# A change to a kernel

A Trainium2 kernel in raw Bass. Each change is traced through the code before it is run; then its result is given, and at the end why.

## The inputs

From the reference program:

~~~python
kernel_name = 'mk_flamingo_gated_d2_seqx_r4_17af46'
~~~

The reference program's inputs, by name, type and shape:

~~~text
x: float32 [8, 256, 512]
ctx_2048: float32 [8, 256, 512]
fside_S2_0: float32 [256]
mask_Bx1x2048_fk1: float32 [8, 1, 512]
g_xattn: float32 [2]
g_ffn: float32 [2]
L0_xattn_Wq: float32 [256, 256]
L0_xattn_bq: float32 [256]
L0_xattn_Wk: float32 [256, 256]
L0_xattn_bk: float32 [256]
L0_xattn_Wv: float32 [256, 256]
L0_xattn_bv: float32 [256]
L0_ffn_w_gate: float32 [2048, 512]
L0_ffn_w_up: float32 [2048, 512]
L0_ffn_w_down: float32 [512, 2048]
L1_xattn_k: float32 [32, 512]
L1_ffn_w_fc: float32 [2048, 512]
L1_ffn_w_proj: float32 [512, 2048]
~~~

## The kernel

This version passes the check below. Parts that the changes do not touch are left out, as marked.

~~~python
from contextlib import ExitStack
import concourse.bass as bass
from concourse import mybir
F32 = mybir.dt.float32
BF16 = mybir.dt.bfloat16
ALU = mybir.AluOpType
ACT = mybir.ActivationFunctionType
AX = mybir.AxisListType
P = 128
B = 8
C = 256
L = 512
# ... lines 13 to 16 left out
UH = 8
# ... lines 18 to 24 left out
BLOCKS = len(Q_PART)
MASK_ROW = BLOCKS * HD
MAX_ROW = MASK_ROW + BLOCKS
# ... lines 28 to 69 left out
        core.x_loaded = [sem(f"x_loaded{i}") for i in range(4)]
# ... lines 71 to 116 left out
def phase_project(core, ctx, A):
    nc, X = core.nc, core.X
    with ExitStack() as free:
# ... lines 120 to 161 left out
        with nc.Block() as block:
# ... lines 163 to 217 left out
            def _(act):
# ... lines 219 to 228 left out
                def pair(i, first):
                    for p in range(2):
# ... lines 231 to 238 left out
                        elif not first:
# ... lines 240 to 281 left out
            def _(dve):
# ... lines 283 to 304 left out
                def pair(i, first, last):
                    for p in range(2):
# ... lines 307 to 311 left out
                        for s in range(2):
# ... lines 313 to 320 left out
                            if s == 0 and not (last and p):
# ... lines 322 to 338 left out
                        elif not first:
# ... lines 340 to 349 left out
                dve.wait_ge(w_step, 1)
                nc.vector.tensor_scalar(core.w_scale, rw_tmp[:], QEPS, None, ALU.add).then_inc(w_step, 1)
                dve.wait_ge(w_step, 2)
                nc.vector.reciprocal(core.w_recip, core.w_scale).then_inc(w_step, 1)
def phase_attention(core, ctx, A):
    nc, X = core.nc, core.X
    DW = UH * L // P
    with ExitStack() as free:
        def sb(name, shape, dt):
            return free.enter_context(nc.sbuf_tensor(name, shape, dt))
        def sem(name):
            return ctx.enter_context(nc.semaphore(name))
        Q = sb("q_stack", [P, 4, UH, L], BF16)
        K = sb("k_stack", [P, 4, UH, L], BF16)
        V = sb("v_all", [P, 2, LT, HEADS, HD + 1], F32)
        mb = sb("mb_b", [P, 2, L], F32)
        pr = sb("probs", [P, 2, 4, L], F32)
        mneg = sb("mneg", [P, 2, LT, UH], F32)
        mm16 = sb("mm16", [P, 2, LT, 2 * UH], BF16)
        mrow = sb("mrow", [2 * UH, L], BF16)
        odd = sb("odd_heads", [P, 2, L], F32)
        den = sb("den", [P, 2, DW], F32)
        inv = sb("inv", [P, 2, DW], F32)
        inv_all = sb("inv_all", [P, 2, L], F32)
        num = sb("num", [P, 2, L], F32)
        S = free.enter_context(nc.psum_tensor("ps_s", [P, 4, L], F32))
        M = free.enter_context(nc.psum_tensor("ps_m", [P, 3, L], F32))
        O = free.enter_context(nc.psum_tensor("ps_o", [P, L], F32))
        RT = M[:, 2, :].bitcast(BF16)
        wc = sb("w_sweep2", [P, 2, 3, L], F32)
        wc_loaded = [sem(f"wc2_loaded{n}") for n in range(2)]
        w_rounded, w_clipped, w_ternary = sem("w_rounded"), sem("w_clipped"), sem("w_ternary")
        gate_ready, o_cleared = sem("gated_mask"), sem("o_cleared")
        zeroed = [sem(f"zeroed{i}") for i in range(4)]
        qk_loaded = [sem(f"qk_loaded{i}") for i in range(4)]
        v_loaded = [sem(f"v_loaded{i}") for i in range(2)]
        m_placed = [sem(f"m_placed{i}") for i in range(2)]
        max_mm, max_red = sem("max_mm"), sem("max_red")
        m_parts, m_split, m_turned, mrow_ready = sem("m_parts"), sem("m_split"), sem("m_turned"), sem("mrow_ready")
        scores_done, exp_done, pv_step, u_ready = (sem(n) for n in ("scores_done", "exp_done", "pv_step", "u_ready"))
        den_out, den_placed, num_placed, inv_out, all_placed = ([sem(n + str(i)) for i in range(2)] for n in (
            "den_out", "den_placed", "num_placed", "inv_out", "all_placed"))
        inv_ready, w_ready, att_ready, x_updated = (sem(n) for n in ("inv_ready", "w_ready", "att_ready", "x_updated"))
        STEPS = 2 * LT
        TILES = UH * LT
        EACH = TILES // STEPS
        HALF = TILES // 2
        STATS_STEP, DEN_STEP, TURN_STEP = 2, 4, 4
        TURN_SLOT = EACH * (TURN_STEP + 1)
        LOADS = 16 * (2 * BLOCKS + 2)
        def tiles(k, more, more2):
            js = range(EACH * k, EACH * (k + 1))
            return [(1, HALF + j, j) if j < HALF else (2, j - HALF, j) for j in js if (more, more2)[j // HALF]]
        def bank(j):
            return (j if j < TURN_SLOT else j + 1) % 3
        def over_batches(eng, batch):
            batch(0, 0, True, False)
            with eng.Fori(0, (B - 2) // 2) as i:
                batch(2 * i + 1, 1, False, False)
                batch(2 * i + 2, 0, False, False)
            batch(B - 1, 1, False, True)
        with nc.Block() as block:
            @block.sync
            def _(sp):
                def load_unit(b, slot, h, fresh=False):
                    for blk in range(BLOCKS):
                        for dst, src, part in ((Q, core.q_parts, Q_PART[blk]), (K, core.k_parts, K_PART[blk])):
                            s = src[bass.ds(b, 1), part, h * P:(h + 1) * P, :]
                            sp.dma_start(dst[blk * HD:(blk + 1) * HD, slot],
                                         s.rearrange("a (h d) l -> d (a h) l", d=HD)).then_inc(qk_loaded[slot], 16)
                    if fresh:
                        sp.wait_ge(zeroed[slot], 2)
                    for dst, src in ((Q, core.mask_q), (K, core.mask_k)):
                        s = src[bass.ds(b, 1)].rearrange("a r l -> r a l").to_broadcast([EXTRA, UH, L])
                        sp.dma_start(dst[MASK_ROW:MASK_ROW + EXTRA, slot], s).then_inc(qk_loaded[slot], 16)
                def load_batch(b, par):
                    sp.dma_start(V[:, par].rearrange("p a h d -> p (a h d)"),
                                 core.v_rows[bass.ds(b, 1)].rearrange("a p n -> p (a n)")).then_inc(v_loaded[par], 16)
                    sp.dma_start(mb[:, par, :], A["mask"][bass.ds(b, 1), 0, :].to_broadcast([P, L]))\
                        .then_inc(v_loaded[par], 16)
# ... lines 430 to 446 stand in the diff
                    sp.dma_start(rows[0], num[HD:P:32, h, :]).then_inc(den_out[h], 16)
                    sp.dma_start(rows[1], odd[HD:P:32, h, :]).then_inc(den_out[h], 16)
                    sp.wait_ge(den_out[h], 32 * (b + 1))
                    sp.dma_start(den[:, h, :], core.den_rows[h].rearrange("q (s n) -> (q s) n", n=DW))\
                        .then_inc(den_placed[h], 16)
                    for g in range(4):
                        sp.dma_start(num[32 * g + HD:32 * g + 32, h, :], odd[32 * g:32 * g + HD, h, :])\
                            .then_inc(num_placed[h], 16)
                def store_inv(u, h):
                    sp.wait_ge(inv_ready, u + 1)
                    sp.dma_start(core.inv_rows[h].rearrange("q (s n) -> (q s) n", n=DW), inv[:, h, :])\
                        .then_inc(inv_out[h], 16)
                def spread_inv(h, b):
                    sp.wait_ge(inv_out[h], 16 * (b + 1))
                    sp.dma_start(inv_all[:, h, :], core.inv_rows[h].unsqueeze(1).to_broadcast([UH, HD, L]))\
                        .then_inc(all_placed[h], 16)
                def batch(b, par, first, last):
                    for h in range(2):
                        u = 2 * b + h
                        if not last:
                            if not first:
                                sp.wait_ge(scores_done, 2 * STEPS * (u - 1))
                            load_unit(b + 1, 2 * (1 - par) + h, h)
                        if not (first and h == 0):
                            gather_den(u - 1, 1 - h, b + h - 1)
                        if h == 1 and not last:
                            if not first:
                                sp.wait_ge(pv_step, 2 * STEPS * b)
                                sp.wait_ge(w_ready, 2 * b)
# ... lines 476 to 485 stand in the diff
                            sp.wait_ge(w_ternary, 3 * u)
                            load_weights(u + 1, 1 - h)
                    if last:
                        gather_den(u, h, b)
                        store_inv(u, h)
                        spread_inv(h, b)
                over_batches(sp, batch)
            @block.gpsimd
            def _(pool):
                for slot in (1, 3):
                    nc.gpsimd.memset(Q[96:P, slot], 0.0).then_inc(zeroed[slot], 1)
                    nc.gpsimd.memset(K[96:P, slot], 0.0).then_inc(zeroed[slot], 1)
                pool.wait_ge(zeroed[1], 2)
                pool.wait_ge(zeroed[3], 2)
                def batch(b, par, first, last):
                    for h in range(2):
                        u = 2 * b + h
                        if not (first and h == 0):
                            normalise(u - 1, 1 - h, 1 - par if h == 0 else par, b + h - 1)
                        if h == 0:
                            pool.wait_ge(v_loaded[par], batch_loads(b, par))
                            nc.gpsimd.tensor_tensor(mb[:, par, :], mb[:, par, :],
                                                    core.tanh_g[:, 0:1].to_broadcast([P, L]), ALU.mult)\
                                .then_inc(gate_ready, 1)
                            pool.wait_ge(gate_ready, b + 1)
                        weights(u, h)
                    if last:
                        normalise(u, h, par, b)
                def normalise(u, h, par, b):
                    pool.wait_ge(all_placed[h], 16 * (b + 1))
                    nc.gpsimd.tensor_tensor(inv_all[:, h, :], inv_all[:, h, :], mb[:, par, :], ALU.mult)\
                        .then_inc(w_ready, 1)
                    pool.wait_ge(w_ready, u + 1)
                    pool.wait_ge(num_placed[h], 64 * (b + 1))
                    nc.gpsimd.tensor_tensor(num[:, h, :], num[:, h, :], inv_all[:, h, :], ALU.mult)\
                        .then_inc(att_ready, 1)
                    pool.wait_ge(att_ready, u + 1)
                    xt = X[:, u:u + 1, :]
                    nc.gpsimd.tensor_tensor(xt, xt, num[:, h:h + 1, :], ALU.add).then_inc(x_updated, 1)
                def weights(u, h):
                    for m in range(3):
                        pool.wait_ge(w_rounded, 3 * u + m + 1)
                        nc.gpsimd.tensor_scalar(wc[:, h, m, :], wc[:, h, m, :], MAGIC + 1.0, MAGIC - 1.0,
                                                ALU.min, ALU.max).then_inc(w_clipped, 1)
                    for m in range(3):
                        pool.wait_ge(w_clipped, 3 * u + m + 1)
                        nc.gpsimd.tensor_scalar(core.w3[:, m].rearrange("p a b -> p (a b)")[:, u * L:(u + 1) * L],
                                                wc[:, h, m, :], MAGIC, None, ALU.subtract).then_inc(w_ternary, 1)
                for b in range(B):
                    batch(b, b % 2, b == 0, b == B - 1)
            @block.scalar
            def _(act):
                def rows_of_max(v, h, before):
                    act.wait_ge(m_turned, v + 1)
# ... lines 540 to 546 stand in the diff
                        if G:
                            act.wait_ge(num_placed[h], 64 * bu)
                        else:
                            act.wait_ge(x_updated, u - 1)
                    nc.scalar.activation((odd if G else num)[:, h, :], O[:], ACT.Copy).then_inc(u_ready, 1)
                def batch(b, par, first, last):
                    for h in range(2):
                        u = 2 * b + h
                        for k in range(STEPS):
                            n = STEPS * u + k
                            for slot in range(2):
                                act.wait_ge(scores_done, 2 * n + slot + 1)
                                if not (first and h == 0 and k < 2):
                                    act.wait_ge(pv_step, n - 1)
                                nc.scalar.activation(pr[:, k % 2, 2 * slot:2 * slot + 2, :],
                                                     S[:, 2 * slot:2 * slot + 2, :], ACT.Exp).then_inc(exp_done, 1)
                                if slot == 0 and k == 0 and not (first and h == 0):
                                    evacuate(u - 1, 1 - h, 1, b + h - 1)
                                if slot == 0 and k == LT:
# ... lines 566 to 571 stand in the diff
                                nc.scalar.activation(wc[:, h, k - 1, :], wc[:, h, k - 1, :], ACT.Identity,
                                                     bias=core.magic, scale=core.w_recip[:, k - 1:k])\
                                    .then_inc(w_rounded, 1)
                    if last:
                        evacuate(u, h, 1, b)
                over_batches(act, batch)
            @block.tensor
            def _(pe):
                def max_tile(v, slot, tile, j):
                    hd, tc = tile // LT, tile % LT
                    n = TILES * v + tile
                    if j == TURN_SLOT + 2:
                        pe.wait_ge(mrow_ready, v)
                    elif TURN_SLOT <= j < TURN_SLOT + 2:
                        pe.wait_ge(max_red, n - 1)
                    elif not (same(v, 0) and tile < 3):
                        pe.wait_ge(max_red, n - 2)
                    nc.tensor.matmul(M[:, bank(j), :], Q[:, slot, hd, tc * P:(tc + 1) * P], K[:, slot, hd, :],
                                     start=True, stop=True).then_inc(max_mm, 1)
                def turn_max(v, h, more):
                    pe.wait_ge(m_split, v + 1)
                    if more:
                        pe.wait_ge(max_red, TILES * v + HALF + TURN_SLOT - 2)
                    for tc in range(LT):
                        mm = nc.tensor.transpose(RT[0:2 * UH, tc * P:(tc + 1) * P], mm16[:, h, tc, :],
                                                 core.ident16[:])
                    mm.then_inc(m_turned, 1)
                def scores(u, slot4, k, pair, first):
                    n = STEPS * u + k
                    if k == 0 and not first:
                        pe.wait_ge(exp_done, 2 * n)
                    elif k > 0:
                        pe.wait_ge(exp_done, 2 * n + pair - 1)
                    for g in (2 * pair, 2 * pair + 1):
                        hd = 2 * g + k // LT
                        mm = nc.tensor.matmul(S[:, g, :], K[:, slot4, hd, (k % LT) * P:(k % LT + 1) * P],
                                              Q[:, slot4, hd, :], start=True, stop=True)
                    mm.then_inc(scores_done, 1)
                def pv(u, par, h, k):
                    G, sc = k // LT, k % LT
                    pe.wait_ge(exp_done, 2 * (STEPS * u + k) + 2)
                    if sc == 0:
                        pe.wait_ge(u_ready, 2 * u + G)
                    for g in range(4):
                        mm = nc.tensor.matmul(O[32 * g:32 * g + HD + 1, :], V[:, par, sc, h * UH + 2 * g + G, :],
                                              pr[:, k % 2, g, :], start=(sc == 0), stop=(sc == LT - 1))
                    mm.then_inc(pv_step, 1)
                pe.wait_ge(qk_loaded[0], LOADS)
                for tile in range(HALF):
                    max_tile(0, 0, tile, HALF + tile)
                for tile in range(HALF, TILES):
                    max_tile(0, 0, tile, tile - HALF)
                pe.wait_ge(qk_loaded[1], LOADS)
                for tile in range(HALF):
                    max_tile(1, 1, tile, HALF + tile)
                    if HALF + tile == TURN_SLOT - 1:
                        pe.wait_ge(o_cleared, 1)
                        turn_max(0, 0, True)
                def batch(b, par, first, last):
                    for h in range(2):
                        u = 2 * b + h
                        start = first and h == 0
                        more = not (last and h == 1)
                        slot4 = 2 * par + h
                        pe.wait_ge(m_placed[h], 16 * (b + 1))
                        for k in range(STEPS):
                            ts = tiles(k, more, not last)
                            def maxima(some):
                                for ahead, tile, j in some:
                                    if j == HALF:
                                        pe.wait_ge(qk_loaded[(slot4 + 2) % 4], slot_loads(b + 1, 1 - par))
                                    max_tile(u + ahead, (slot4 + ahead) % 4, tile, j)
                            scores(u, slot4, k, 0, start)
                            maxima(ts[0:1])
                            scores(u, slot4, k, 1, start)
                            maxima(ts[1:2])
                            if k == 0:
                                if not start:
                                    pv(u - 1, par if h else 1 - par, 1 - h, STEPS - 1)
                                if h == 0:
# ... lines 652 to 655 left out
                            if k == TURN_STEP and more:
                                turn_max(u + 1, 1 - h, not last)
                    if last:
# ... lines 659 to 661 left out
            def _(dve):
# ... lines 663 to 681 left out
                for slot in (0, 2):
                    nc.vector.memset(Q[96:P, slot], 0.0).then_inc(zeroed[slot], 1)
                    nc.vector.memset(K[96:P, slot], 0.0).then_inc(zeroed[slot], 1)
# ... lines 685 to 692 left out
                def batch(b, par, first, last):
                    for h in range(2):
                        u = 2 * b + h
                        start = first and h == 0
                        more = not (last and h == 1)
                        for k in range(STEPS):
                            if k == TURN_STEP and more:
                                split_max(u + 1, 1 - h, start)
                            for ahead, tile, j in tiles(k, more, not last):
# ... lines 702 to 706 left out
                    if last:
# ... lines 708 to 728 left out
def phase_bitlinear(core, ctx, A):
    nc, X = core.nc, core.X
    with ExitStack() as free:
# ... lines 732 to 762 left out
        with nc.Block() as block:
            @block.sync
            def _(sp):
                def tile(t, par, first, last):
# ... lines 767 to 774 left out
            def _(pe):
# ... lines 776 to 801 left out
                def tile(t, par, first, last):
                    pe.wait_ge(xT_ready, t + 1)
                    for c in range(NCH):
# ... lines 805 to 813 left out
                        if c == 2 and not last:
# ... lines 815 to 817 left out
                    if last:
# ... lines 819 to 823 left out
            def _(act):
# ... lines 825 to 847 left out
                def tile(t, par, first, last):
                    for c in range(NCH):
# ... lines 850 to 858 left out
                        if c == 2 and not last:
# ... lines 860 to 864 left out
                    if last:
# ... lines 866 to 871 left out
            def _(dve):
# ... lines 873 to 920 left out
                def tile(t, par, first, last):
# ... lines 922 to 926 left out
                    for c in range(NCH):
# ... lines 928 to 934 left out
                        if c == 0 and not last:
# ... lines 936 to 951 left out
                    if last:
# ... lines 953 to 957 left out
            def _(pool):
                def tile(t, par, first, last):
# ... lines 960 to 1195 left out
def phase_fp8_layer(core, ctx, A, out):
# ... lines 1197 to 1200 left out
    NP = HT // 2
# ... lines 1202 to 1204 left out
    with ExitStack() as free:
# ... lines 1206 to 1253 left out
        with nc.Block() as block:
# ... lines 1255 to 1371 left out
            def _(dve):
# ... lines 1373 to 1403 left out
                last = mx[:, NP - 1:NP]
                nc.vector.tensor_reduce(last, flat(F(NP - 1)), AX.X, ALU.max).then_inc(mx_part, 1)
                dve.wait_ge(mx_part, XP + NP)
                nc.vector.tensor_scalar(last, last, col(C1), None, ALU.mult).then_inc(mx_part, 1)
# ... lines 1408 to 1442 left out
    core = Core()
    core.nc = nc
    core.q_parts = nc.dram_tensor("q_parts", (B, 3, C, L), BF16, kind="Internal").ap()
    core.k_parts = nc.dram_tensor("k_parts", (B, 3, C, L), BF16, kind="Internal").ap()
    core.v_rows = nc.dram_tensor("v_rows", (B, P, LT * HEADS * (HD + 1)), F32, kind="Internal").ap()
    core.den_rows = nc.dram_tensor("den_rows", (2, UH, L), F32, kind="Internal").ap()
    core.inv_rows = nc.dram_tensor("inv_rows", (2, UH, L), F32, kind="Internal").ap()
    core.mask_q = nc.dram_tensor("mask_q", (B, EXTRA, L), BF16, kind="Internal").ap()
    core.mask_k = nc.dram_tensor("mask_k", (B, EXTRA, L), BF16, kind="Internal").ap()
# ... lines 1452 to 1454 left out
        core.X = sb("X", [P, ROWT, L], F32)
        core.mean = sb("mean", [P, ROWT], F32)
        core.rstd = sb("rstd", [P, ROWT], F32)
        core.gates = sb("gates", [P, 4], F32)
        core.tanh_g = sb("tanh_g", [P, 4], F32)
        core.ident = sb("ident_sb", [P, P], F32)
        core.ident16 = sb("ident16", [P, P], BF16)
        columns = sb("columns", [P, 16], F32)
        core.warm, core.magic, core.down_gain = columns[:, 0:1], columns[:, 1:2], columns[:, 2:3]
        core.w_scale, core.w_recip = columns[:, 3:6], columns[:, 6:9]
        core.w8_scale, core.w8_max = columns[:, 9:11], columns[:, 11:13]
        core.bn = sb("bn", [P, ROWT, 6], F32)
        core.ln_tmp = sb("ln_tmp", [P, 4, ROWT], F32)
        core.stats_step, core.var_ready, core.std_ready = (ctx.enter_context(nc.semaphore(n)) for n in (
            "stats_step", "var_ready", "std_ready"))
        phase_setup(core, ctx, A)
        phase_project(core, ctx, A)
        core.w3 = sb("w3", [P, 3, 4, FF], BF16)
        core.w8 = core.w3[:, 0:2]
# ... lines 1474 to 1514 left out
~~~

## The check

Each version is built for the chip and then run in the instruction-level simulator with its race detector on. The run must end, and the outputs must be finite and agree with the reference within bounds. A version can fail by a data race, a semaphore race, a deadlock, NaN or inf, wrong values, a read of memory that it has not written, or a refusal by the build. The simulator fills memory that was never written with NaN and refuses most reads of bytes that still belong to an earlier tile. The race detector takes semaphore waits and drains, with what follows from them, as order. Queue order serves between TensorE's matmuls and transposes, except in the row-tile case below; on another engine it does not order a compute instruction's write after an earlier compute instruction's read, whatever the distance. It also counts as data races, when nothing orders them, two engines on one PSUM bank and 32-partition quadrant, reads included; two matmuls from different row tiles of one tiling mode into one bank and quadrant; and two Pool instructions in which different Q7 cores both read or both write the same 16 partitions, the cores being counted from each operand's start partition. A wait on an engine's compute instruction covers its earlier compute instructions. Most reads of SBUF or PSUM bytes last written under another tensor's name are refused, padding included.

## Change 1, to the kernel above

~~~diff
--- before.py
+++ after.py
@@ -430,17 +430,11 @@
                 def load_weights(u, h):
                     sp.dma_start(wc[:, h], A["w3"][bass.ds(u, 1)].rearrange("a p m l -> p (a m) l"))\
                         .then_inc(wc_loaded[h], 16)
-                def place_max(v, slot, h):
-                    sp.wait_ge(mrow_ready, v + 1)
-                    sp.dma_start(Q[MAX_ROW:MAX_ROW + 2, slot], mrow[:]).then_inc(m_placed[h], 16)
                 load_unit(0, 0, 0, fresh=True)
                 load_unit(0, 1, 1, fresh=True)
                 load_batch(0, 0)
                 load_weights(0, 0)
                 load_weights(1, 1)
-                sp.wait_ge(zeroed[2], 2)
-                sp.wait_ge(zeroed[3], 2)
-                place_max(0, 0, 0)
                 def gather_den(u, h, b):
                     sp.wait_ge(u_ready, 2 * u + 2)
                     rows = core.den_rows[h].rearrange("(g two) l -> two g l", two=2)
@@ -476,10 +470,6 @@
                             load_batch(b + 1, 1 - par)
                         if not (first and h == 0):
                             store_inv(u - 1, 1 - h)
-                        if h == 0:
-                            place_max(u + 1, 2 * par + 1, 1)
-                        elif not last:
-                            place_max(u + 1, 2 * (1 - par), 0)
                         if not (first and h == 0):
                             spread_inv(1 - h, b + h - 1)
                         if not (first and h == 0) and not (last and h):
@@ -540,7 +530,13 @@
                     if not same(v, 0):
                         act.wait_ge(m_placed[1 - h], 16 * before)
                     nc.scalar.activation(mrow[:], RT[0:2 * UH, 0:L], ACT.Copy).then_inc(mrow_ready, 1)
+                def place_max(v, slot, h):
+                    act.wait_ge(mrow_ready, v + 1)
+                    act.dma_start(Q[MAX_ROW:MAX_ROW + 2, slot], mrow[:]).then_inc(m_placed[h], 16)
                 rows_of_max(0, 0, 0)
+                act.wait_ge(zeroed[2], 2)
+                act.wait_ge(zeroed[3], 2)
+                place_max(0, 0, 0)
                 def evacuate(u, h, G, bu):
                     act.wait_ge(pv_step, STEPS * u + LT * (G + 1))
                     if not (isinstance(bu, int) and bu == 0):
@@ -566,6 +562,8 @@
                                     evacuate(u, h, 0, b)
                                 if slot == 0 and k == TURN_STEP + 1 and not (last and h == 1):
                                     rows_of_max(u + 1, 1 - h, b + 1)
+                                if slot == 1 and k == TURN_STEP + 1 and not (last and h == 1):
+                                    place_max(u + 1, 2 * par + 1 if h == 0 else 2 * (1 - par), 1 - h)
                             if 1 <= k <= 3:
                                 if k == 1:
                                     act.wait_ge(wc_loaded[h], 16 * (b + 1))
~~~

### Trace

1. The diff, hunk by hunk.
- Hunk 1 (sync): removes `place_max` from SP, with the prologue waits `zeroed[2]>=2`, `zeroed[3]>=2` and the call `place_max(0, 0, 0)`. Touches `mrow_ready`, `m_placed`, `Q[MAX_ROW:MAX_ROW + 2, slot]`, `mrow`.
- Hunk 2 (sync `batch`): removes the two in-loop calls, each carrying `sp.wait_ge(mrow_ready, v + 1)`.
- Hunk 3 (scalar): adds `place_max` on ACT, and after `rows_of_max(0, 0, 0)` the two `zeroed` waits and `place_max(0, 0, 0)`.
- Hunk 4 (scalar `batch`): calls `place_max(u + 1, ..., 1 - h)` at slot 1, k = `TURN_STEP + 1` = 5.

2. Legality. `mrow` and `Q` are both BF16 in SBUF, so nothing is cast. The Trainium skill, "DMA: Bandwidth & Descriptors", states that SP and ACT both issue plain DMAs through HWDGE. The slot argument is a Python integer in every call, since `par` and `h` are integers. No space is added. The instruction is legal.

3. Arguments and counts. Old calls: h=0 gave (u+1, 2par+1, 1); h=1 and not last gave (u+1, 2(1−par), 0). The new expression gives the same triples and skips only (last, h=1). Trips: u=0 places v=1 in slot 1 on `m_placed[1]`; u=1 places v=2 in slot 2 on `m_placed[0]`; u=2 (b=1, par=1) places v=3 in slot 3; u=14 (b=7, par=1) places v=15 in slot 3. So v goes to slot v%4 and `m_placed[v%2]` reaches 16(v//2+1), which is PE's `16 * (b + 1)`. Totals are 128 on each semaphore, as before.

4. Read of `mrow`. The DMA follows `act.wait_ge(mrow_ready, v + 1)`, and the copy in `rows_of_max(v)` raises `mrow_ready` to v+1 earlier in ACT's own stream (slot 0 of the same k). The wait can be met and orders the read. The next overwrite waits `m_placed[1 - h] >= 16 * before`: `rows_of_max(1, 1, 1)` needs `m_placed[0]>=16`, from the prologue DMA; `rows_of_max(2, 0, 1)` needs `m_placed[1]>=16`, from u=0; `rows_of_max(3, 1, 2)` needs `m_placed[0]>=32`, from u=1. Each DMA is issued one unit earlier on ACT, so no cycle forms.

5. The DMA's write to the max rows of Q against its other users.
- Readers before: `max_tile(v)` reads `Q[:, slot]` on all partitions. `turn_max(v)` follows those matmuls on PE, and `m_turned` → copy → `mrow_ready` carries the order to the DMA. `scores(v−4)` is earlier still on PE.
- The mask DMA of `load_unit` into `Q[MASK_ROW:MASK_ROW + EXTRA, slot]`: PE waits on `qk_loaded` before the first `max_tile(v)`, so the same chain covers it. For v=2 that is `j == HALF` in u=0.
- The next `load_unit` into that slot waits `scores_done >= 2 * STEPS * (u - 1)`, and those scores followed PE's `m_placed` wait. With b=1, h=0, slot 0 is reloaded after unit 0's 16 score groups (STEPS=8 if LT=4; LT's line is left out, and L/P=4).
- Increments of `m_placed[h]`: placing v+2 follows `m_turned` for v+2, issued in unit v+1, after PE's wait for unit v. No wait can be met by two different increments.
All four close on semaphore chains that do not pass through SP's queue order.

6. The removed waits on `zeroed[2]` and `zeroed[3]`. What on SP stood behind them? The first trip, `batch(0, 0, True, False)`, h=0, runs `load_unit(1, 2, 0)` with `fresh=False`, and `first` skips the `scores_done` wait. After the change SP's waits before this point are only `zeroed[0]>=2` and `zeroed[1]>=2`, from the two `fresh=True` loads. `load_unit(1, 2, 0)` issues
`sp.dma_start(dst[MASK_ROW:MASK_ROW + EXTRA, slot], s)` into `Q[..., 2]` and `K[..., 2]`.
The memsets are, on DVE, `for slot in (0, 2): memset(Q[96:P, slot]); memset(K[96:P, slot])`. `zeroed[0]>=2` covers the slot 0 pair only; the slot 2 pair comes later in DVE's stream. Nothing SP has waited on follows them.

7. Do the bytes overlap? `MASK_ROW = BLOCKS * HD`, with both values left out. The printed lines give HD: `(h d)` splits 128 channels with UH=8 heads, and `32 * g + HD:32 * g + 32` receives HD partitions, so HD=16. The `fresh` wait sits between the block DMAs and the mask DMAs, so in slots 0 and 1 the block rows go unguarded against a memset of 96 to 127 while the mask rows are guarded. Unguarded block rows must end at or below partition 96, and the full-partition reads `Q[:, slot]` need every row below 96 written. With BLOCKS=6, MASK_ROW=96 and MAX_ROW=102. Even for a smaller BLOCKS, the mask rows must fill up to 96 and MAX_ROW's rows, which `max_tile` reads before they are placed, must lie in written or zeroed rows; the guard shows the mask write reaches the zeroed range. So the mask DMA for slot 2 and DVE's memset of slot 2 write the same bytes with no order between them: a write-write race, in `Q` and in `K`.

8. Does the moved wait help? ACT now waits on `zeroed[2]` and `zeroed[3]`, but SP takes no wait on any ACT semaphore before `load_unit(1, 2, 0)`. The order reaches ACT, not SP.

9. Slot 3. In b=0, h=0, after the load, `gather_den`, `store_inv`, `spread_inv` and the weights block are all skipped by `first and h == 0`; the removed `place_max(1, 1, 1)` was the only wait there. At h=1 `load_unit(1, 3, 1)` is issued next, again with `first`. `zeroed[1]>=2` covers Pool's slot 1 pair, not its slot 3 pair. The mask DMAs into slot 3 race Pool's memsets in the same way.

10. Other effects of the lost `mrow_ready` waits on SP. `load_batch(1, 1)` fills fresh buffers. `spread_inv` keeps `inv_out`, which derives from `inv_ready`; most of DVE's lines are left out, so what covers the reuse of `inv_all` is not visible. `load_weights` keeps `w_ternary >= 3 * u`. These come later than step 6 in any case.

11. Weighing. The moved DMA itself is legal, counted correctly and ordered. The fault lies in the waits that left SP: the mask DMAs into slots 2 and 3 and the memsets of `Q[96:P]` and `K[96:P]` have no semaphore path between them on any schedule, and this is met in the first trip. If a memset landed last, it would zero the mask rows, but the detector meets the unordered writes first. The forecast is a data race on the mask rows of slot 2.

Verdict before the run: it fails with a data race (chance of passing: 5 in 100).

### Result

The version failed with a data race.

~~~text
RaceCondition: Single-core race (core 0)
WRITE(q_stack) without proper synchronization with prior op WRITE(q_stack) which is DVE instruction #186, but this WRITE is only synchronized with DVE instructions through #185. The current op is SDMA packets on HWDGE queue of SP (qSPDynamicHW) engines 0,1,2,3,4,5,6,7 (#141 on engine 0).
Prior Instruction I-4556 : DVE Memset out=[dt.uint32@q_stack_set+790528:[[8192, 32], [1, 2048]]] mode=Const constant=0  update:S[zeroed2]++1
Current Instruction I-1146 :  SP DMACopy out=[dt.bfloat16@q_stack_set+1581056:[[16384, 8], [512, 8], [1, 512]]] in=[dt.bfloat16@mask_q_set+4096:[[512, 8], [0, 8], [1, 512]]] queue=qSPDynamicHW mode=Copy oob_is_err=True cce_op=AluOpType.bypass single_packet=False ant_dge_precooked=True  update:S[qk_loaded2]+=16
~~~

## Trying a fix

Steps 6 and 7 found this fault: the current write I-1146 is the mask DMA of `load_unit(1, 2, 0)` on qSPDynamicHW, and the prior write is DVE's memset #186, updating `zeroed2`, while SP is synchronised only through #185. Steps 8 and 9 add ACT's misplaced waits and slot 3.

~~~diff
--- before.py
+++ after.py
@@ -436,4 +436,6 @@
                 load_weights(0, 0)
                 load_weights(1, 1)
+                sp.wait_ge(zeroed[2], 2)
+                sp.wait_ge(zeroed[3], 2)
                 def gather_den(u, h, b):
                     sp.wait_ge(u_ready, 2 * u + 2)
~~~

SP again follows both memset pairs before it fills slots 2 and 3, and `qk_loaded` carries that order to PE's full-partition reads. The placement DMA stays on ACT. The waits stand where the passing kernel had them, so no cycle is expected. The remaining risk is a lost `mrow_ready` order on SP; the printed chains through `u_ready`, `inv_ready` and `x_updated` cover the later DMAs, with only DVE's left-out lines unseen. Chance of passing: 91 in 100.

The patched version passed the check.

The run confirms that the two waits, back on SP, cure the race, for slot 3 as well, with the placement DMA still on ACT; the patched version was not run on a chip. They also hold back the block-row DMAs of slots 2 and 3, as before the change, though only the mask DMAs need them. ACT's copies look redundant, since the order reaches `place_max` through SP, `qk_loaded` and PE.

## Why change 1 failed

The deciding rule is in the check and the code: the memsets of `Q[96:P, slot]` and `K[96:P, slot]` must be ordered before the mask DMA of `load_unit` into that slot. Before the change, SP's prologue waits did this for slots 2 and 3.

A chip is exposed too: the Trainium skill, "Trainium Architecture — The Big Picture", states that engines run in parallel and synchronize only through semaphores. A late memset would zero the mask rows (not run).

The trace in hindsight. Steps 6 and 7 decided the case, and they hold. Step 7 inferred HD=16, BLOCKS=6 and MASK_ROW=96 from printed lines, since the values of `HD` and `BLOCKS` are left out; the message confirms partition 96 and shows 8 mask rows, 96 to 103, so the overlap doubt is settled. Step 5 assumed LT=4, also left out. Step 9's slot 3 race is unreported; the patched version closes it with `zeroed[3]`. Step 10 left the reuse of `inv_all` open. The patched version passes without SP's `mrow_ready` waits. The order also shows in printed lines: `normalise` raises `x_updated`, `evacuate` waits on it before `u_ready`, and SP's `gather_den` waits on `u_ready`.

To carry over. When a DMA moves to another issuing engine together with the waits standing beside it, check which later instructions on the old queue relied on each wait. A wait for a one-time memset may guard the loads that follow it, not the instruction that was moved.
